# Expert-tile pipeline: four-way unrolled loop, four-deep input prefetch, and an extra stage before the down projection

A Trainium2 kernel in raw Bass, reviewed for correctness before it was run.

## The reference

~~~python
import numpy as np
import jax
import jax.numpy as jnp
def _softmax(x, axis=-1):
    return jax.nn.softmax(x, axis=axis)
def _gelu(x):
    return jax.nn.gelu(x, approximate=True)
def _silu(x):
    return jax.nn.silu(x)
def _sigmoid(x):
    return jax.nn.sigmoid(x)
def _layernorm(x, axis=-1, eps=1e-05):
    m = jnp.mean(x, axis=axis, keepdims=True)
    v = jnp.var(x, axis=axis, keepdims=True)
    return (x - m) / jnp.sqrt(v + eps)
def _scatter_add(tgt, idx, src, axis=0):
    return tgt.at[idx].add(src)
def _segment_sum(src, seg, n):
    return jax.ops.segment_sum(src, seg, n)
kernel_name = 'mk_xattn_ffn_d1_seqx_r4_c86462'
def setup_inputs(seed: int=0):
    np.random.seed(seed)
    _w = jnp.asarray
    def _rec_inputs():
        import jax
        import jax.numpy as jnp
        _rk = jax.random.key(seed)
        x = -0.0002928 + 1 * jax.random.normal(jax.random.fold_in(_rk, 1), (128, 128, 256), jnp.float32)
        _lenS = 128 - jax.random.randint(jax.random.fold_in(_rk, 7), (128,), 0, max(1, 128 // 4) + 1, jnp.int32)
        _lenS2 = 128 - jax.random.randint(jax.random.fold_in(_rk, 8), (128,), 0, max(1, 128 // 4) + 1, jnp.int32)
        _ctx_1024P = jax.random.normal(jax.random.fold_in(_rk, 11), (128, 16, 256), jnp.float32)
        _ctx_1024c = jax.random.dirichlet(jax.random.fold_in(_rk, 511), 0.3 * jnp.ones((16,), jnp.float32), (128, 128))
        _ctx_1024t = jnp.einsum('bsk,bkd->bsd', _ctx_1024c, _ctx_1024P)
        _ctx_1024t = _ctx_1024t * jax.lax.rsqrt(jnp.mean(jnp.square(_ctx_1024t)) + 1e-12) * 0.953939
        ctx_1024 = -1.39393e-06 + 0.999914 * (_ctx_1024t + 0.3 * jax.random.normal(jax.random.fold_in(_rk, 611), (128, 128, 256), jnp.float32))
        return (x, ctx_1024)
    x, ctx_1024 = _rec_inputs()
    def _L0_xattn_setup():
        import jax, jax.numpy as jnp
        import numpy as np
        B, T, D, H = (2, 512, 256, 16)
        DH = D // H
        key = jax.random.key(seed)
        ks = jax.random.split(key, 11)
        s = 1.0 / np.sqrt(D)
        return {'q': jax.random.normal(ks[0], (B, T, D), jnp.float32), 'k': jax.random.normal(ks[1], (B, T, D), jnp.float32), 'v': jax.random.normal(ks[2], (B, T, D), jnp.float32), 'wq_w': jax.random.normal(ks[3], (D, D), jnp.float32) * s, 'wq_b': jnp.zeros((D,), jnp.float32), 'wk_w': jax.random.normal(ks[4], (D, D), jnp.float32) * s, 'wk_b': jnp.zeros((D,), jnp.float32), 'wv_w': jax.random.normal(ks[5], (D, D), jnp.float32) * s, 'wv_b': jnp.zeros((D,), jnp.float32), 'wo_w': jax.random.normal(ks[6], (D, D), jnp.float32) * s, 'wo_b': jnp.zeros((D,), jnp.float32)}
    _L0_xattn_all = _L0_xattn_setup()
    _L0_xattn_in = {k: v for k, v in _L0_xattn_all.items() if k in ('wq_w', 'wq_b', 'wk_w', 'wk_b', 'wv_w', 'wv_b', 'wo_w', 'wo_b')}
    del _L0_xattn_all
    def _L0_ffn_setup():
        import jax, jax.numpy as jnp
        import numpy as np
        B, S, D = (2, 512, 256)
        I = 128
        E = 16
        TOP_K = 2
        def _mlp(x, wg, wu, wd):
            return jnp.einsum('bsi,id->bsd', jax.nn.silu(x @ wg) * (x @ wu), wd)
        key = jax.random.key(seed)
        ks = jax.random.split(key, 10)
        sc_d = 1.0 / np.sqrt(D)
        sc_i = 1.0 / np.sqrt(I)
        return {'x': jax.random.normal(ks[0], (B, S, D), dtype=jnp.float32), 'gate_w': jax.random.normal(ks[1], (D, E), dtype=jnp.float32) * sc_d, 'gate_b': jnp.zeros((E,), dtype=jnp.float32), 'shared_wg': jax.random.normal(ks[2], (D, I), dtype=jnp.float32) * sc_d, 'shared_wu': jax.random.normal(ks[3], (D, I), dtype=jnp.float32) * sc_d, 'shared_wd': jax.random.normal(ks[4], (I, D), dtype=jnp.float32) * sc_i, 'experts_wg': jax.random.normal(ks[5], (E, D, I), dtype=jnp.float32) * sc_d, 'experts_wu': jax.random.normal(ks[6], (E, D, I), dtype=jnp.float32) * sc_d, 'experts_wd': jax.random.normal(ks[7], (E, I, D), dtype=jnp.float32) * sc_i}
    _L0_ffn_all = _L0_ffn_setup()
    _L0_ffn_in = {k: v for k, v in _L0_ffn_all.items() if k in ('gate_w', 'gate_b', 'shared_wg', 'shared_wu', 'shared_wd', 'experts_wg', 'experts_wu', 'experts_wd')}
    del _L0_ffn_all
    return {'x': x, 'ctx_1024': ctx_1024, 'L0_xattn_wq_w': _L0_xattn_in['wq_w'], 'L0_xattn_wq_b': _L0_xattn_in['wq_b'], 'L0_xattn_wk_w': _L0_xattn_in['wk_w'], 'L0_xattn_wk_b': _L0_xattn_in['wk_b'], 'L0_xattn_wv_w': _L0_xattn_in['wv_w'], 'L0_xattn_wv_b': _L0_xattn_in['wv_b'], 'L0_xattn_wo_w': _L0_xattn_in['wo_w'], 'L0_xattn_wo_b': _L0_xattn_in['wo_b'], 'L0_ffn_gate_w': _L0_ffn_in['gate_w'], 'L0_ffn_gate_b': _L0_ffn_in['gate_b'], 'L0_ffn_shared_wg': _L0_ffn_in['shared_wg'], 'L0_ffn_shared_wu': _L0_ffn_in['shared_wu'], 'L0_ffn_shared_wd': _L0_ffn_in['shared_wd'], 'L0_ffn_experts_wg': _L0_ffn_in['experts_wg'], 'L0_ffn_experts_wu': _L0_ffn_in['experts_wu'], 'L0_ffn_experts_wd': _L0_ffn_in['experts_wd']}
def reference(x, ctx_1024, L0_xattn_wq_w, L0_xattn_wq_b, L0_xattn_wk_w, L0_xattn_wk_b, L0_xattn_wv_w, L0_xattn_wv_b, L0_xattn_wo_w, L0_xattn_wo_b, L0_ffn_gate_w, L0_ffn_gate_b, L0_ffn_shared_wg, L0_ffn_shared_wu, L0_ffn_shared_wd, L0_ffn_experts_wg, L0_ffn_experts_wu, L0_ffn_experts_wd):
    import jax
    import jax.numpy as jnp
    def _L0_xattn_ref(q, k, v, wq_w, wq_b, wk_w, wk_b, wv_w, wv_b, wo_w, wo_b):
        import jax, jax.numpy as jnp
        import numpy as np
        B, T, D, H = (2, 512, 256, 16)
        DH = D // H
        b, t, d = q.shape
        wq = (q @ wq_w.T + wq_b).reshape(b, t, H, DH)
        wk = (k @ wk_w.T + wk_b).reshape(b, t, H, DH)
        wv = (v @ wv_w.T + wv_b).reshape(b, t, H, DH)
        scores = jnp.einsum('bthd,bshd->bhts', wq, wk) / jnp.sqrt(jnp.float32(DH))
        probs = jax.nn.softmax(scores, axis=-1)
        attn = jnp.einsum('bhts,bshd->bthd', probs, wv)
        attn = attn.reshape(b, t, d)
        return attn @ wo_w.T + wo_b
    def _L0_ffn_ref(x, gate_w, gate_b, shared_wg, shared_wu, shared_wd, experts_wg, experts_wu, experts_wd):
        import jax, jax.numpy as jnp
        import numpy as np
        B, S, D = (2, 512, 256)
        I = 128
        E = 16
        TOP_K = 2
        def _mlp(x, wg, wu, wd):
            return jnp.einsum('bsi,id->bsd', jax.nn.silu(x @ wg) * (x @ wu), wd)
        router_logits = jax.nn.sigmoid(x @ gate_w + gate_b)
        expert_values, expert_indices = jax.lax.top_k(router_logits, k=TOP_K)
        expert_values = expert_values / jnp.sum(expert_values, axis=-1, keepdims=True)
        hg = jnp.einsum('bsd,edi->bsei', x, experts_wg)
        hu = jnp.einsum('bsd,edi->bsei', x, experts_wu)
        all_outputs = jnp.einsum('bsei,eid->bsed', jax.nn.silu(hg) * hu, experts_wd)
        selected = jnp.take_along_axis(all_outputs, expert_indices[..., None], axis=2)
        expert_weighted = jnp.sum(expert_values[..., None] * selected, axis=2)
        return x + _mlp(x, shared_wg, shared_wu, shared_wd) + expert_weighted
    x = x + _L0_xattn_ref(_layernorm(x, axis=-1), ctx_1024, ctx_1024, L0_xattn_wq_w, L0_xattn_wq_b, L0_xattn_wk_w, L0_xattn_wk_b, L0_xattn_wv_w, L0_xattn_wv_b, L0_xattn_wo_w, L0_xattn_wo_b)
    x = x + _L0_ffn_ref(_layernorm(x, axis=-1), L0_ffn_gate_w, L0_ffn_gate_b, L0_ffn_shared_wg, L0_ffn_shared_wu, L0_ffn_shared_wd, L0_ffn_experts_wg, L0_ffn_experts_wu, L0_ffn_experts_wd)
    return x
_drawn_inputs = setup_inputs
def setup_inputs(seed=0):
    import zlib
    import numpy as np
    out = dict(_drawn_inputs(seed))
    spreads = {'L0_xattn_wq_b': (0.0, 0.1),
     'L0_xattn_wk_b': (0.0, 0.1),
     'L0_xattn_wv_b': (0.0, 0.1),
     'L0_xattn_wo_b': (0.0, 0.1),
     'L0_ffn_gate_b': (0.0, 0.1)}
    factors = {}
    for name, (base, spread) in spreads.items():
        noise = np.random.default_rng([zlib.crc32(name.encode()), seed]).standard_normal(out[name].shape)
        drawn = base * np.exp(spread * noise) if base else spread * noise
        out[name] = jnp.asarray(drawn.astype(out[name].dtype))
    for name, factor in factors.items():
        out[name] = (out[name] * factor).astype(out[name].dtype)
    return out
~~~

## The kernel before

This version passed the check below.

Parts that the change does not touch are left out, as marked.

~~~python
import concourse.bass as bass
from concourse import mybir
from contextlib import ExitStack
fp32 = mybir.dt.float32
fp16 = mybir.dt.float16
bf16 = mybir.dt.bfloat16
u32 = mybir.dt.uint32
i32 = mybir.dt.int32
ALU = mybir.AluOpType
ACT = mybir.ActivationFunctionType
AX = mybir.AxisListType
P = 128
H, DH = 16, 16
TOP_K = 2
LN_EPS = 1e-5
SIGMOID_ONE = 17.5
class Batch:
    def __init__(self, pair, offset, batches):
        self.pair, self.offset, self.batches = pair, offset, batches
        self.number = pair * 2 + offset
        self.slot = offset % 2
    def before(self, n):
        return Batch(self.pair, self.offset - n, self.batches)
    def exists(self):
        return not isinstance(self.number, int) or 0 <= self.number < self.batches
def after(engine, signal, batch, each=1):
    if batch.exists():
        engine.wait_ge(signal, batch.pair * (2 * each) + (batch.offset + 1) * each)
def landed(engine, signals, batch):
    if batch.exists():
        engine.wait_ge(signals[batch.slot], batch.pair * 16 + (batch.offset // 2 + 1) * 16)
def after_first(engine, *events):
    for signal, batch in events:
        if batch.exists():
            after(engine, signal, batch)
            return
def for_all_steps(engine, batches, depth, step):
    for i in range(4):
        step(Batch(0, i, batches))
    with engine.Fori(2, batches // 2 - 1) as pair:
        for u in range(2):
            step(Batch(pair, u, batches))
    for i in range(batches - 2, batches + depth):
        step(Batch(0, i, batches))
def xattn_moe_kernel(nc, x, ctx_in, wq_t, wq_b, wk_t, wk_b, wv_t, wv_b, wo_t, wo_b,
                     gate_w, gate_b, shared_gu, shared_d, experts_gu, experts_d, out):
    TOKENS, D = x.shape
    BATCHES = TOKENS // P
    E = gate_w.shape[1]
    I = shared_d.shape[0]
    DC = D // P
    HC = 4
    REGION = TOKENS
    TILES = TOP_K * TOKENS // P + E
    TC = -(-TILES // P)
    TABLE_STEPS = 16
    xs_dram = nc.dram_tensor("expert_in", [E * REGION, D], fp32).ap()
    ys_dram = nc.dram_tensor("expert_out", [TILES * P, D], fp32).ap()
    base_dram = nc.dram_tensor("without_experts", [TOKENS, D], fp32).ap()
    with ExitStack() as stack:
        def sb(name, shape, dt=fp32):
            return stack.enter_context(nc.sbuf_tensor(name, shape, dt))
        def pb(name, shape, dt=fp32):
            return stack.enter_context(nc.psum_tensor(name, shape, dt))
        def sem(name):
            return stack.enter_context(nc.semaphore(name))
# ... lines 67 to 73 left out
        sd_sb = sb("sd_sb", [P, D])
        eg_sb = sb("eg_sb", [P, E, DC, 2 * I])
        ed_sb = sb("ed_sb", [P, E, D])
        bias_row = sb("bias_row", [1, 2, D])
        bias_rep = sb("bias_rep", [1, 2, HC * P])
# ... lines 79 to 162 left out
        tile_iota = sb("tile_iota", [P, TC])
        last_tile = sb("last_tile", [P, 1])
        per_tile = sb("per_tile", [P, 3, TC, E])
        sums = sb("sums", [P, 3, TC])
        table_col = sb("table_col", [P, 2, TC])
        expert_tab = sb("expert_tab", [1, TC * P], i32)
        row_tab = sb("row_tab", [1, TC * P], i32)
        zeros = sb("zeros", [P, D])
        gate_sum = sb("gate_sum", [P, BATCHES])
        xe = two("xe", [P, D])
        xe_t = two("xe_t", [P, DC, P])
        te = two("te", [P, I])
        ge = two("ge", [P, I])
        he = two("he", [P, I])
        he_t = two("he_t", [P, P])
        ye = two("ye", [P, D])
        out_row = sb("out_row", [P, BATCHES * TOP_K], u32)
        gather_row = two("gather_row", [P, TOP_K], u32)
        first = two("first", [P, D])
# ... lines 182 to 201 left out
        ps_o = b5[:, :].rearrange("p (c r w) -> p c r w", c=HC, r=4)
        pe_xe = [ps_s[:, n, 0:D].rearrange("p (c t) -> p c t", c=DC) for n in range(2)]
        pe_gu = [ps_s[:, 2 + n, 0:2 * I] for n in range(2)]
        pe_h = [b4[:, 0:P], b5[:, 0:P]]
        pe_y = [b6[:, 0:D], b7[:, 0:D]]
        w_in, w_in2 = sem("w_in"), sem("w_in2")
        consts, bias_split, bias_in, setup_v, setup_pe, setup_done = (
            sem(n) for n in ("consts", "bias_split", "bias_in", "setup_v", "setup_pe", "setup_done"))
        setup_p = sem("setup_p")
        zeroed = sem("zeroed")
        x_in = [sem(f"x_in{n}") for n in range(2)]
        c_in = [sem(f"c_in{n}") for n in range(2)]
        base_out = [sem(f"base_out{n}") for n in range(2)]
        names = """stats1_done mv1_done ve1_done rstd1_done xn_done x_res_done
            xc_turned xc_kept q_made q_hi_done q_done k_made k_hi_done k_lo_done v_made v_done
            scores_made max_taken max_hi_done max_lo_done max_turned max_kept shifted_made
            probs_done pv_made pv_kept o_turned rec_done o_done
            ot_made ot_kept wo_made x1_done stats2_done mv2_done ve2_done rstd2_done xn2_done
            x2_turned x2_kept gu_made biased_done key_done topv_done topi_done expert_done
            chosen_done chosen_bf_done tanh_done gate_exp act_done h_done rank_made seen_done
            rank_done rank2_done slotf_done slot_done h_turned h_kept sd_made base_done
            both_done sent counted table tables_turned tables_kept shift_done gate_done
            xe_turned xe_kept ge_made te_done ge_done he_done he_turned he_kept ye_made ye_done
            gather_row_done gather_stood part_done gates_done total_done""".split()
        S = {n: sem(n) for n in names}
        xe_in, ye_out, first_in, second_in, rest_in, total_out = (
            [sem(f"{name}{n}") for n in range(2)]
            for name in ("xe_in", "ye_out", "first_in", "second_in", "rest_in", "total_out"))
        block = stack.enter_context(nc.Block())
        def rows(dram, batch):
            return dram[bass.ds(batch.number * P, P), :]
        @block.sync
        def _(sp):
            chunked = lambda w: w.rearrange("(c p) n -> p c n", p=P)
            for dst, src in ((wq_plain[:], chunked(wq_t)), (wk_plain[:], chunked(wk_t)),
                             (bias_row[:, 0, :], wq_b), (bias_row[:, 1, :], wk_b),
                             (wv_sb[:], chunked(wv_t)), (wo_sb[:], chunked(wo_t)),
# ... lines 239 to 246 left out
            for e in range(E):
                sp.dma_start(xs_dram[e * REGION:e * REGION + P, :], zeros[:]).then_inc(zeroed, 16)
            sp.wait_ge(bias_split, 5)
            for n in range(3):
                sp.dma_start(bias3[n:n + 1, :, :], bias_parts[:, n, :, :]).then_inc(bias_in, 16)
            sp.dma_start(eg_sb[:], experts_gu.rearrange("e (c p) n -> p e c n", p=P)).then_inc(w_in2, 16)
            sp.dma_start(ed_sb[:], experts_d.rearrange("e p n -> p e n")).then_inc(w_in2, 16)
            def step(i):
                b = i.before(-1)
                if b.exists():
# ... lines 257 to 263 left out
                if b.exists():
                    after(sp, S["x_res_done"], i)
                    after(sp, S["xn_done"], i)
                    sp.dma_start(x_sb[b.slot][:], rows(x, b)).then_inc(x_in[b.slot], 16)
            for_all_steps(sp, BATCHES, 2, step)
            for n in range(2):
                sp.wait_ge(base_out[n], BATCHES // 2 * 16)
            sp.wait_ge(S["sent"], 32 * BATCHES)
            sp.wait_ge(S["tables_kept"], 2)
            def tile_step(i):
                if i.exists():
                    after(sp, S["xe_turned"], i.before(2))
                    row = sp.value_load(row_tab[0:1, bass.ds(i.number, 1)], min_val=0,
                                        max_val=E * REGION - P)
                    sp.dma_start(xe[i.slot][:], xs_dram[bass.ds(row, P), :]).then_inc(xe_in[i.slot], 16)
                o = i.before(3)
                if o.exists():
                    after(sp, S["ye_done"], o)
                    sp.dma_start(rows(ys_dram, o), ye[o.slot][:]).then_inc(ye_out[o.slot], 16)
            for_all_steps(sp, TILES, 3, tile_step)
            def last_step(i):
                if i.exists():
                    after(sp, S["part_done"], i.before(2))
                    sp.dma_start(rest[i.slot][:], rows(base_dram, i)).then_inc(rest_in[i.slot], 16)
                o = i.before(1)
                if o.exists():
                    after(sp, S["total_done"], o)
                    sp.dma_start(rows(out, o), total[o.slot][:]).then_inc(total_out[o.slot], 16)
            for_all_steps(sp, BATCHES, 1, last_step)
            for n in range(2):
                sp.wait_ge(total_out[n], BATCHES // 2 * 16)
        @block.gpsimd
        def _(pool):
            g = nc.gpsimd
            def stand(b, signal):
                after(pool, signal, b.before(2))
                g.tensor_tensor(spare_pool[b.slot][:], minus_half[:], minus_half[:],
                                ALU.add).then_inc(signal, 1)
            g.iota(col_iota[:], pattern=[[1, P]], base=0, channel_multiplier=0,
                   allow_small_or_imprecise_dtypes=True)
# ... lines 304 to 319 left out
            g.memset(ones_e[:], 1.0).then_inc(consts, 1)
            pool.wait_ge(consts, 2)
            def norm_pow(b, source, target, ready, free, done):
                after(pool, ready, b)
                after(pool, free, b.before(2))
                g.tensor_tensor(target[b.slot][:], source[b.slot][:], minus_half[:],
                                ALU.pow).then_inc(done, 1)
            def scatter_free(b, k):
                if k == 0 and isinstance(b.number, int) and b.number == 0:
                    pool.wait_ge(zeroed, 16 * E)
                after(pool, S["slot_done"], b)
                if k:
                    pool.wait_ge(S["sent"], b.pair * 64 + b.offset * 32 + 16)
                else:
                    after(pool, S["sent"], b.before(1), 32)
            def scatter(b, k):
                g.indirect_dma_start(
                    xs_dram[:, :], bass.IndirectOffsetOnAxis(ap=slot_int[b.slot][:, k:k + 1], axis=0),
                    xn2[b.slot][:], None).then_inc(S["sent"], 16)
            norm_pow(Batch(0, 0, BATCHES), ve1, rstd1, S["ve1_done"], S["xn_done"], S["rstd1_done"])
            def step(i):
                b = i.before(2)
                if b.exists():
# ... lines 343 to 349 left out
                if i.exists():
                    if isinstance(i.number, int) and i.number == 0:
                        pool.wait_ge(setup_done, 1)
                    landed(pool, x_in, i)
                    after(pool, S["x1_done"], i.before(2))
                    g.tensor_tensor(x_res[i.slot][:], x_sb[i.slot][:], attn_bias[:],
                                    ALU.add).then_inc(S["x_res_done"], 1)
# ... lines 357 to 359 left out
                if b.exists():
                    after(pool, S["xn2_done"], b)
                    after(pool, S["base_done"], b.before(2))
                    g.tensor_tensor(both[b.slot][:], x1[b.slot][:], xn2[b.slot][:],
                                    ALU.add).then_inc(S["both_done"], 1)
                    scatter_free(b, 0)
                    after(pool, S["rank_made"], b)
                    after(pool, S["seen_done"], b.before(1))
                    g.tensor_tensor(seen[:], seen[:], chosen_bf[b.slot][:],
                                    ALU.add).then_inc(S["seen_done"], 1)
                    scatter(b, 0)
            for_all_steps(pool, BATCHES, 2, step)
            scatter_free(Batch(0, BATCHES - 1, BATCHES), 1)
            scatter(Batch(0, BATCHES - 1, BATCHES), 1)
            pool.wait_ge(S["shift_done"], 4 * E + 2)
            for n in range(2):
                pool.wait_ge(ye_out[n], TILES // 2 * 16)
            def last_step(i):
                if not i.exists():
                    return
                landed(pool, first_in, i.before(2))
                landed(pool, second_in, i.before(2))
                g.tensor_copy(gather_row[i.slot][:], out_row[:, bass.ds(i.number * TOP_K, TOP_K)]
                              ).then_inc(S["gather_row_done"], 1)
                after(pool, S["gather_row_done"], i)
                after(pool, S["total_done"], i.before(2))
                stand(i, S["gather_stood"])
                for k, (dst, signal) in enumerate(((first, first_in), (second, second_in))):
                    g.indirect_dma_start(dst[i.slot][:], None, ys_dram[:, :], bass.IndirectOffsetOnAxis(
                        ap=gather_row[i.slot][:, k:k + 1], axis=0)).then_inc(signal[i.slot], 16)
            for_all_steps(pool, BATCHES, 0, last_step)
        @block.scalar
        def _(act):
            a = nc.scalar
            def copy(dst, src):
                return a.activation(dst, src, ACT.Copy)
            act.wait_ge(setup_v, 1)
            def step(i):
# ... lines 398 to 410 left out
                if s.exists():
                    after(act, S["max_turned"], s)
                    after(act, S["shifted_made"], s.before(2), 4)
                    copy(max_t[s.slot][:], ps_mt).then_inc(S["max_kept"], 1)
                if i.exists():
                    after(act, S["k_made"], i)
                    after(act, S["shifted_made"], i.before(2), 4)
                    copy(k_hi[i.slot][:].rearrange("p c t -> p (c t)"), ps_k).then_inc(S["k_hi_done"], 1)
                if o.exists():
                    after(act, S["x2_turned"], o)
                    after(act, S["gu_made"], o.before(2))
                    copy(xn2_t[o.slot][:], ps_x2).then_inc(S["x2_kept"], 1)
                def exps(r):
                    act.wait_ge(S["shifted_made"], s.pair * 8 + s.offset * 4 + r + 1)
                    after(act, S["pv_made"], s.before(2))
                    a.activation(probs[s.slot][:, r, :, :], ps_s[:, r, :].rearrange("p (c t) -> p c t", c=HC),
                                 ACT.Exp, scale=DH ** -0.5).then_inc(S["probs_done"], 1)
                if s.exists():
                    exps(0)
                    exps(1)
                if o.exists():
                    after(act, S["biased_done"], o)
                    after(act, S["act_done"], o.before(2))
# ... lines 434 to 443 left out
                if o.exists():
                    after(act, S["topv_done"], o)
                    a.activation(gate_all[:, bass.ds(o.number, 1), :], top_v[o.slot][:, 0:TOP_K].rearrange("p (a b) -> p a b", a=1),
                                 ACT.Exp, scale=-1.0).then_inc(S["gate_exp"], 1)
                if s.exists():
# ... lines 449 to 451 left out
                if o.exists():
                    after(act, S["h_turned"], o)
                    after(act, S["sd_made"], o.before(2))
                    copy(h_t[o.slot][:], ps_h).then_inc(S["h_kept"], 1)
            for_all_steps(act, BATCHES, 2, step)
            def tile_step(i):
                t, h = i.before(1), i.before(2)
                if i.exists():
                    after(act, S["xe_turned"], i)
                    after(act, S["ge_made"], i.before(2))
                    copy(xe_t[i.slot][:], pe_xe[i.slot]).then_inc(S["xe_kept"], 1)
                if t.exists():
                    after(act, S["ge_made"], t)
                    after(act, S["ge_done"], t.before(2))
                    a.activation(te[t.slot][:], pe_gu[t.slot][:, 0:I], ACT.Tanh, scale=0.5
                                 ).then_inc(S["te_done"], 1)
            for_all_steps(act, TILES, 3, tile_step)
        @block.vector
        def _(dve):
            v = nc.vector
            def stand(slot):
                v.memset(spare_dve[slot][:], 0.0)
            dve.wait_ge(consts, 1)
            v.tensor_copy(row_iota[:], row_int[:])
            v.tensor_scalar(row_int2[:, 0:1], row_int[:], 3, None, ALU.bitwise_and)
            v.tensor_scalar(row_int2[:, 1:2], row_int[:], 4, 1, ALU.logical_shift_right,
                            ALU.bitwise_and).then_inc(setup_v, 1)
            dve.wait_ge(setup_v, 1)
            v.tensor_copy(row_mod4[:], row_int2[:, 0:1])
            v.tensor_copy(low_half[:], row_int2[:, 1:2])
            v.tensor_scalar(ident[:], col_iota[:], row_iota[:, 0:1], None, ALU.is_equal)
            v.tensor_scalar(ident_bf[:], col_iota[:], row_iota[:, 0:1], None, ALU.is_equal)
            v.tensor_scalar(earlier[:], col_iota[:], row_iota[:, 0:1], None,
                            ALU.is_gt).then_inc(setup_v, 1)
            dve.wait_ge(setup_v, 2)
            for c in range(HC):
                v.tensor_scalar(pick[:, c, :], row_mod4[:, 0:1].to_broadcast([P, P]), float(c),
                                None, ALU.is_equal)
            dve.wait_ge(w_in, 16 * 12)
            rep = lambda t: t.rearrange("p c (h w) -> p c h w", w=DH).unsqueeze(3).to_broadcast([P, DC, H, 2, DH])
# ... lines 492 to 515 left out
            def stats_of(b, source, ready, stats, mv, ve, sems, free_mv, free_ve):
                if isinstance(ready, list):
                    landed(dve, ready, b)
                else:
                    after(dve, ready, b)
                v.bn_stats(stats[b.slot][:], source[b.slot][:]).then_inc(S[sems[0]], 1)
# ... lines 522 to 527 left out
                v.tensor_scalar_add(ve[b.slot][:], mv[b.slot][:, 1:2], LN_EPS).then_inc(S[sems[2]], 1)
            def normalise(b, source, target, mv, rstd, ready, done, free, each=1):
                after(dve, ready, b)
                after(dve, free, b.before(2), each)
                v.tensor_scalar(target[b.slot][:], source[b.slot][:], mv[b.slot][:, 0:1],
                                rstd[b.slot][:, 0:1], ALU.subtract, ALU.mult).then_inc(done, 1)
            def stats_x(b):
                stats_of(b, x_sb, x_in, stats1, mv1, ve1, ("stats1_done", "mv1_done", "ve1_done"),
                         S["xn_done"], S["rstd1_done"])
            def normalise_x(b):
                normalise(b, x_sb, xn, mv1, rstd1, S["rstd1_done"], S["xn_done"], S["xc_turned"])
            stats_x(Batch(0, 0, BATCHES))
            normalise_x(Batch(0, 0, BATCHES))
            def step(i):
                s, o, n = i.before(1), i.before(2), i.before(-1)
                if s.exists():
                    for r in range(4):
                        dve.wait_ge(S["scores_made"], s.pair * 8 + s.offset * 4 + r + 1)
                        after(dve, S["max_lo_done"], s.before(2))
                        v.tensor_reduce(neg_max[s.slot][:, r, :], ps_s[:, r, :].rearrange("p (c t) -> p c t", c=HC),
                                        axis=AX.X, op=ALU.max, negate=True).then_inc(S["max_taken"], 1)
                    after(dve, S["max_taken"], s, 4)
                    after(dve, S["max_turned"], s.before(2))
                    v.tensor_copy(max_parts[s.slot][:, :, 0:HC], neg_max[s.slot][:]).then_inc(S["max_hi_done"], 1)
                    after(dve, S["max_hi_done"], s)
                    v.tensor_tensor(max_parts[s.slot][:, :, HC:2 * HC], neg_max[s.slot][:],
                                    max_parts[s.slot][:, :, 0:HC], ALU.subtract).then_inc(S["max_lo_done"], 1)
# ... lines 555 to 561 left out
                if i.exists():
                    after(dve, S["q_hi_done"], i)
                    after(dve, S["shifted_made"], i.before(2), 4)
                    v.tensor_tensor(q_sb[i.slot][:].rearrange("p c t -> p (c t)"), ps_q, q_hi[i.slot][:],
                                    ALU.subtract).then_inc(S["q_done"], 1)
                if o.exists():
                    normalise(o, x1, xn2, mv2, rstd2, S["rstd2_done"], S["xn2_done"], S["sent"], 32)
                if n.exists():
                    stats_x(n)
                if i.exists():
                    after(dve, S["k_hi_done"], i)
                    after(dve, S["shifted_made"], i.before(2), 4)
                    v.tensor_tensor(k_lo[i.slot][:].rearrange("p c t -> p (c t)"), ps_k,
                                    k_hi[i.slot][:].rearrange("p c t -> p (c t)"),
# ... lines 576 to 669 left out
            dve.wait_ge(S["tables_turned"], 1)
            v.tensor_copy(expert_tab[:], b6[0:1, 0:TC * P])
            v.tensor_copy(row_tab[:], b7[0:1, 0:TC * P]).then_inc(S["tables_kept"], 2)
            link(v.tensor_tensor(out_shift[:, 0:E], tiles_end[:], tiles[:], ALU.subtract))
# ... lines 674 to 683 left out
            for n in range(2 * E):
                at = (slice(None), n % 2, slice(n // 2, n // 2 + 1))
                dve.wait_ge(S["shift_done"], 2 * n + 1)
                v.tensor_scalar(shift_part[:], slots, edge[at], jump[at], ALU.is_ge, ALU.mult).then_inc(S["shift_done"], 1)
# ... lines 688 to 696 left out
            dve.wait_ge(S["gate_done"], 2)
            v.tensor_tensor(gate_sum[:], gate_all[:, :, 0], gate_all[:, :, 1], ALU.add).then_inc(S["gate_done"], 1)
            dve.wait_ge(S["gate_done"], 3)
            v.reciprocal(gate_sum[:], gate_sum[:]).then_inc(S["gate_done"], 1)
            dve.wait_ge(S["gate_done"], 4)
            v.tensor_tensor(gate_all[:], gate_all[:], gate_sum[:].unsqueeze(2).to_broadcast([P, BATCHES, TOP_K]),
                            ALU.mult).then_inc(S["gate_done"], 1)
            dve.wait_ge(S["gate_done"], 5)
            def tile_step(i):
                t, h = i.before(1), i.before(2)
                if h.exists():
                    after(dve, S["he_turned"], h)
                    after(dve, S["ye_made"], h.before(2))
                    v.tensor_copy(he_t[h.slot][:], pe_h[h.slot]).then_inc(S["he_kept"], 1)
                if t.exists():
                    after(dve, S["te_done"], t)
                    v.scalar_tensor_tensor(ge[t.slot][:], te[t.slot][:], 1.0, pe_gu[t.slot][:, 0:I],
                                           ALU.add, ALU.mult).then_inc(S["ge_done"], 1)
                    after(dve, S["ge_done"], t)
                    after(dve, S["he_turned"], t.before(2))
                    v.scalar_tensor_tensor(he[t.slot][:], ge[t.slot][:], 0.5, pe_gu[t.slot][:, I:2 * I],
                                           ALU.mult, ALU.mult).then_inc(S["he_done"], 1)
                if h.exists():
                    after(dve, S["ye_made"], h)
                    landed(dve, ye_out, h.before(2))
                    v.tensor_copy(ye[h.slot][:], pe_y[h.slot]).then_inc(S["ye_done"], 1)
            for_all_steps(dve, TILES, 3, tile_step)
            def last_step(i):
                if not i.exists():
                    return
                after(dve, S["total_done"], i.before(2))
                stand(i.slot)
                v.tensor_copy(gates[i.slot][:], gate_all[:, bass.ds(i.number, 1), :].rearrange("p a b -> p (a b)")
                              ).then_inc(S["gates_done"], 1)
                after(dve, S["gates_done"], i)
                landed(dve, first_in, i)
                landed(dve, rest_in, i)
                v.scalar_tensor_tensor(part[i.slot][:], first[i.slot][:], gates[i.slot][:, 0:1], rest[i.slot][:],
                                       ALU.mult, ALU.add).then_inc(S["part_done"], 1)
                after(dve, S["part_done"], i)
                landed(dve, second_in, i)
                landed(dve, total_out, i.before(2))
                v.scalar_tensor_tensor(total[i.slot][:], second[i.slot][:], gates[i.slot][:, 1:2], part[i.slot][:],
                                       ALU.mult, ALU.add).then_inc(S["total_done"], 1)
            for_all_steps(dve, BATCHES, 0, last_step)
        @block.tensor
        def _(pe):
            t = nc.tensor
            def mm(dst, left, right, first=True, last=True, shared=False):
                return t.matmul(dst, left, right, start=first, stop=last, skip_group_check=shared)
            pe.wait_ge(w_in, 16 * 12)
            pe.wait_ge(setup_p, 4)
            pe.wait_ge(setup_v, 2)
            for c in range(DC):
                mm(b4[:, 0:D], bv_rep[:, c, :], wo_sb[:, c, :], c == 0, False)
            mm(b4[:, 0:D], ones_row[:], wo_b_row[:], False, True)
            mm(b5[:, 0:E], ones_row[:], gate_b_row[:]).then_inc(setup_pe, 1)
            pe.wait_ge(setup_done, 1)
            pe.wait_ge(bias_in, 48)
            def step(i):
                s, o = i.before(1), i.before(2)
                if s.exists():
# ... lines 759 to 761 left out
                    for c in range(HC):
                        for k in (k_hi, k_lo):
                            for r in range(4):
                                g = slice(32 * r, 32 * r + 32)
                                m = mm(ps_s[:, r, c * P:(c + 1) * P], q_sb[s.slot][g, c, :], k[s.slot][g, c, :],
                                       c == 0 and k is k_hi, k is k_lo, True)
                                if c == HC - 1 and k is k_lo:
                                    m.then_inc(S["scores_made"], 1)
                if o.exists():
                    after(pe, S["o_done"], o)
                    after_first(pe, (S["base_done"], o.before(1)), (S["v_done"], i.before(1)),
                                (S["max_kept"], s.before(1)))
                    for c in range(DC):
                        m = t.transpose(ps_ot[:, c, :], o_sb[o.slot][:, c * P:(c + 1) * P], ident[:])
                    m.then_inc(S["ot_made"], 1)
                if i.exists():
                    after(pe, S["xn_done"], i)
                    landed(pe, c_in, i)
                    after_first(pe, (S["o_done"], o), (S["rank_done"], o.before(1)),
                                (S["k_lo_done"], i.before(1)))
                    for c in range(DC):
                        t.transpose(ps_xc[:, c, :], xn[i.slot][:, c * P:(c + 1) * P], ident[:])
                    for c in range(DC):
                        m = t.transpose(ps_xc[:, DC + c, :], c_sb[i.slot][:, c * P:(c + 1) * P], ident[:])
                    m.then_inc(S["xc_turned"], 1)
                if o.exists():
# ... lines 788 to 816 left out
                if s.exists():
                    after(pe, S["max_kept"], s)
                    for c in range(HC):
                        for n in range(3):
                            for r in range(4):
# ... lines 822 to 826 left out
                                if c == HC - 1 and n == 2:
                                    m.then_inc(S["shifted_made"], 1)
                if o.exists():
                    after(pe, S["x2_kept"], o)
# ... lines 831 to 834 left out
                if i.exists():
                    after(pe, S["max_kept"], s)
                    for c in range(DC):
                        m = mm(ps_v, xc_t[i.slot][:, DC + c, :], wv_sb[:, c, :], c == 0, c == DC - 1)
                    m.then_inc(S["v_made"], 1)
                if o.exists():
                    after(pe, S["chosen_bf_done"], o)
                    after(pe, S["seen_done"], o.before(1))
                    after_first(pe, (S["k_lo_done"], i), (S["o_done"], o))
                    mm(ps_rank, earlier[:], chosen_bf[o.slot][:], True, False)
                    mm(ps_rank, ones_bf[:], seen[:], False, True).then_inc(S["rank_made"], 1)
                if s.exists():
                    after(pe, S["probs_done"], s, 4)
                    after(pe, S["v_done"], s)
                    after(pe, S["x2_kept"], o)
                    for c in range(HC):
                        for r in range(4):
                            g = slice(32 * r, 32 * r + 32)
                            m = mm(ps_pv[g, c, :], v_sb[s.slot][:, 4 * c + r, :], probs[s.slot][:, r, c, :])
                    m.then_inc(S["pv_made"], 1)
                if o.exists():
                    after(pe, S["h_done"], o)
                    t.transpose(ps_h, h_sb[o.slot][:], ident[:]).then_inc(S["h_turned"], 1)
                    after(pe, S["h_kept"], o)
                    after_first(pe, (S["v_done"], i), (S["max_kept"], s), (S["ot_kept"], o))
                    mm(ps_sd, h_t[o.slot][:], sd_sb[:]).then_inc(S["sd_made"], 1)
                if s.exists():
                    after(pe, S["pv_kept"], s)
                    after_first(pe, (S["rank_done"], o), (S["k_lo_done"], i))
                    for c in range(HC):
                        m = t.transpose(b5[:, c * P:(c + 1) * P], o_un[s.slot][:, c, :], ident[:])
                    m.then_inc(S["o_turned"], 1)
            for_all_steps(pe, BATCHES, 2, step)
            pe.wait_ge(S["seen_done"], BATCHES)
            pe.wait_ge(S["o_done"], BATCHES)
            mm(b5[:, 0:E], ones_bf[:], seen[:]).then_inc(S["counted"], 1)
            pe.wait_ge(S["table"], TABLE_STEPS)
            pe.wait_ge(S["pv_kept"], BATCHES)
            pe.wait_ge(S["h_kept"], BATCHES)
            for n, table in enumerate((b6, b7)):
                for c in range(TC):
                    m = mm(table[0:1, c * P:(c + 1) * P], table_col[:, n, c:c + 1], ident[:])
            m.then_inc(S["tables_turned"], 1)
            pe.wait_ge(w_in2, 32)
            pe.wait_ge(S["tables_kept"], 2)
            pe.wait_ge(S["base_done"], BATCHES)
            def tile_step(i):
                t, h = i.before(1), i.before(2)
                if h.exists():
                    after(pe, S["he_done"], h)
                    after(pe, S["he_kept"], h.before(2))
                    tr = nc.tensor.transpose(pe_h[h.slot], he[h.slot][:], ident[:])
                    tr.then_inc(S["he_turned"], 1)
                if i.exists():
                    landed(pe, xe_in, i)
                    after(pe, S["xe_kept"], i.before(2))
                    for c in range(DC):
                        m = nc.tensor.transpose(pe_xe[i.slot][:, c, :], xe[i.slot][:, c * P:(c + 1) * P], ident[:])
                    m.then_inc(S["xe_turned"], 1)
                if t.exists():
                    e = pe.value_load(expert_tab[0:1, bass.ds(t.number, 1)], min_val=0, max_val=E - 1)
                    after(pe, S["xe_kept"], t)
                    after(pe, S["he_done"], t.before(2))
                    for c in range(DC):
                        m = mm(pe_gu[t.slot], xe_t[t.slot][:, c, :],
                               eg_sb[:, bass.ds(e, 1), c, :].rearrange("p a n -> p (a n)"), c == 0, c == DC - 1)
                    m.then_inc(S["ge_made"], 1)
                if h.exists():
                    e = pe.value_load(expert_tab[0:1, bass.ds(h.number, 1)], min_val=0, max_val=E - 1)
                    after(pe, S["he_kept"], h)
                    after(pe, S["ye_done"], h.before(2))
                    mm(pe_y[h.slot], he_t[h.slot][:], ed_sb[:, bass.ds(e, 1), :].rearrange("p a n -> p (a n)")
                       ).then_inc(S["ye_made"], 1)
            for_all_steps(pe, TILES, 3, tile_step)
def kernel(**inputs):
    import numpy as np
    import concourse.bacc as bacc
    from concourse.bass_utils import run_bass_kernel_spmd
    a = {name: np.asarray(value) for name, value in inputs.items()}
    x = a["x"]
    rows = lambda n: a[n].reshape(1, -1)
    turned = lambda n: np.ascontiguousarray(a[n].T)
    D = x.shape[-1]
# ... lines 918 to 931 left out
    operands = [nc.dram_tensor(name, value.shape, fp32, kind="ExternalInput").ap() for name, value in arrays.items()]
    out = nc.dram_tensor("out", (x.shape[0] * x.shape[1], D), fp32, kind="ExternalOutput").ap()
    xattn_moe_kernel(nc, *operands, out)
    result = run_bass_kernel_spmd(nc, [arrays], core_ids=[0])
    return result.results[0]["out"].reshape(x.shape)
~~~

## The change

The loop over the 272 expert tiles is unrolled by four instead of two. Its input buffer `xe` and semaphores `xe_in` grow to four slots, so the sync engine can fetch rows further ahead. On the tensor engine, both expert-index loads move to the head of each step and the down projection runs three tiles behind the input transpose, so each engine finds its operands ready. `Batch`, `after`, `landed` and `for_all_steps` take the unroll factor as a parameter, and the hand-written wait values are rewritten through `after(..., nth)`.

~~~diff
--- before.py
+++ after.py
@@ -14,35 +14,40 @@
 TOP_K = 2
 LN_EPS = 1e-5
 SIGMOID_ONE = 17.5
 class Batch:
-    def __init__(self, pair, offset, batches):
-        self.pair, self.offset, self.batches = pair, offset, batches
-        self.number = pair * 2 + offset
+    def __init__(self, turn, offset, batches, unroll=2):
+        self.turn, self.offset, self.batches, self.unroll = turn, offset, batches, unroll
+        self.number = turn * unroll + offset
         self.slot = offset % 2
+        self.slot4 = offset % 4
     def before(self, n):
-        return Batch(self.pair, self.offset - n, self.batches)
+        return Batch(self.turn, self.offset - n, self.batches, self.unroll)
     def exists(self):
         return not isinstance(self.number, int) or 0 <= self.number < self.batches
-def after(engine, signal, batch, each=1):
+def after(engine, signal, batch, each=1, nth=None):
     if batch.exists():
-        engine.wait_ge(signal, batch.pair * (2 * each) + (batch.offset + 1) * each)
+        nth = each if nth is None else nth
+        engine.wait_ge(signal, batch.turn * (batch.unroll * each) + batch.offset * each + nth)
 def landed(engine, signals, batch):
     if batch.exists():
-        engine.wait_ge(signals[batch.slot], batch.pair * 16 + (batch.offset // 2 + 1) * 16)
+        n = len(signals)
+        engine.wait_ge(signals[batch.offset % n],
+                       batch.turn * (batch.unroll // n * 16) + (batch.offset // n + 1) * 16)
 def after_first(engine, *events):
     for signal, batch in events:
         if batch.exists():
             after(engine, signal, batch)
             return
-def for_all_steps(engine, batches, depth, step):
-    for i in range(4):
-        step(Batch(0, i, batches))
-    with engine.Fori(2, batches // 2 - 1) as pair:
-        for u in range(2):
-            step(Batch(pair, u, batches))
-    for i in range(batches - 2, batches + depth):
-        step(Batch(0, i, batches))
+def for_all_steps(engine, batches, depth, step, unroll=2):
+    peeled = 2 * unroll
+    for i in range(peeled):
+        step(Batch(0, i, batches, unroll))
+    with engine.Fori(peeled // unroll, batches // unroll - 1) as turn:
+        for u in range(unroll):
+            step(Batch(turn, u, batches, unroll))
+    for i in range(batches - unroll, batches + depth):
+        step(Batch(0, i, batches, unroll))
 def xattn_moe_kernel(nc, x, ctx_in, wq_t, wq_b, wk_t, wk_b, wv_t, wv_b, wo_t, wo_b,
                      gate_w, gate_b, shared_gu, shared_d, experts_gu, experts_d, out):
     TOKENS, D = x.shape
     BATCHES = TOKENS // P
@@ -168,9 +173,9 @@
         expert_tab = sb("expert_tab", [1, TC * P], i32)
         row_tab = sb("row_tab", [1, TC * P], i32)
         zeros = sb("zeros", [P, D])
         gate_sum = sb("gate_sum", [P, BATCHES])
-        xe = two("xe", [P, D])
+        xe = [sb(f"xe{n}", [P, D]) for n in range(4)]
         xe_t = two("xe_t", [P, DC, P])
         te = two("te", [P, I])
         ge = two("ge", [P, I])
         he = two("he", [P, I])
@@ -223,11 +228,12 @@
             both_done sent counted table tables_turned tables_kept shift_done gate_done
             xe_turned xe_kept ge_made te_done ge_done he_done he_turned he_kept ye_made ye_done
             gather_row_done gather_stood part_done gates_done total_done""".split()
         S = {n: sem(n) for n in names}
-        xe_in, ye_out, first_in, second_in, rest_in, total_out = (
+        xe_in = [sem(f"xe_in{n}") for n in range(4)]
+        ye_out, first_in, second_in, rest_in, total_out = (
             [sem(f"{name}{n}") for n in range(2)]
-            for name in ("xe_in", "ye_out", "first_in", "second_in", "rest_in", "total_out"))
+            for name in ("ye_out", "first_in", "second_in", "rest_in", "total_out"))
         block = stack.enter_context(nc.Block())
         def rows(dram, batch):
             return dram[bass.ds(batch.number * P, P), :]
         @block.sync
@@ -271,17 +277,17 @@
             sp.wait_ge(S["sent"], 32 * BATCHES)
             sp.wait_ge(S["tables_kept"], 2)
             def tile_step(i):
                 if i.exists():
-                    after(sp, S["xe_turned"], i.before(2))
+                    after(sp, S["xe_turned"], i.before(4))
                     row = sp.value_load(row_tab[0:1, bass.ds(i.number, 1)], min_val=0,
                                         max_val=E * REGION - P)
-                    sp.dma_start(xe[i.slot][:], xs_dram[bass.ds(row, P), :]).then_inc(xe_in[i.slot], 16)
-                o = i.before(3)
+                    sp.dma_start(xe[i.slot4][:], xs_dram[bass.ds(row, P), :]).then_inc(xe_in[i.slot4], 16)
+                o = i.before(6)
                 if o.exists():
                     after(sp, S["ye_done"], o)
                     sp.dma_start(rows(ys_dram, o), ye[o.slot][:]).then_inc(ye_out[o.slot], 16)
-            for_all_steps(sp, TILES, 3, tile_step)
+            for_all_steps(sp, TILES, 6, tile_step, 4)
             def last_step(i):
                 if i.exists():
                     after(sp, S["part_done"], i.before(2))
                     sp.dma_start(rest[i.slot][:], rows(base_dram, i)).then_inc(rest_in[i.slot], 16)
@@ -328,9 +334,9 @@
                 if k == 0 and isinstance(b.number, int) and b.number == 0:
                     pool.wait_ge(zeroed, 16 * E)
                 after(pool, S["slot_done"], b)
                 if k:
-                    pool.wait_ge(S["sent"], b.pair * 64 + b.offset * 32 + 16)
+                    after(pool, S["sent"], b, 32, 16)
                 else:
                     after(pool, S["sent"], b.before(1), 32)
             def scatter(b, k):
                 g.indirect_dma_start(
@@ -420,9 +426,9 @@
                     after(act, S["x2_turned"], o)
                     after(act, S["gu_made"], o.before(2))
                     copy(xn2_t[o.slot][:], ps_x2).then_inc(S["x2_kept"], 1)
                 def exps(r):
-                    act.wait_ge(S["shifted_made"], s.pair * 8 + s.offset * 4 + r + 1)
+                    after(act, S["shifted_made"], s, 4, r + 1)
                     after(act, S["pv_made"], s.before(2))
                     a.activation(probs[s.slot][:, r, :, :], ps_s[:, r, :].rearrange("p (c t) -> p c t", c=HC),
                                  ACT.Exp, scale=DH ** -0.5).then_inc(S["probs_done"], 1)
                 if s.exists():
@@ -464,9 +470,9 @@
                     after(act, S["ge_made"], t)
                     after(act, S["ge_done"], t.before(2))
                     a.activation(te[t.slot][:], pe_gu[t.slot][:, 0:I], ACT.Tanh, scale=0.5
                                  ).then_inc(S["te_done"], 1)
-            for_all_steps(act, TILES, 3, tile_step)
+            for_all_steps(act, TILES, 3, tile_step, 4)
         @block.vector
         def _(dve):
             v = nc.vector
             def stand(slot):
@@ -541,9 +547,9 @@
             def step(i):
                 s, o, n = i.before(1), i.before(2), i.before(-1)
                 if s.exists():
                     for r in range(4):
-                        dve.wait_ge(S["scores_made"], s.pair * 8 + s.offset * 4 + r + 1)
+                        after(dve, S["scores_made"], s, 4, r + 1)
                         after(dve, S["max_lo_done"], s.before(2))
                         v.tensor_reduce(neg_max[s.slot][:, r, :], ps_s[:, r, :].rearrange("p (c t) -> p c t", c=HC),
                                         axis=AX.X, op=ALU.max, negate=True).then_inc(S["max_taken"], 1)
                     after(dve, S["max_taken"], s, 4)
@@ -702,9 +708,9 @@
             v.tensor_tensor(gate_all[:], gate_all[:], gate_sum[:].unsqueeze(2).to_broadcast([P, BATCHES, TOP_K]),
                             ALU.mult).then_inc(S["gate_done"], 1)
             dve.wait_ge(S["gate_done"], 5)
             def tile_step(i):
-                t, h = i.before(1), i.before(2)
+                t, h, d = i.before(1), i.before(2), i.before(3)
                 if h.exists():
                     after(dve, S["he_turned"], h)
                     after(dve, S["ye_made"], h.before(2))
                     v.tensor_copy(he_t[h.slot][:], pe_h[h.slot]).then_inc(S["he_kept"], 1)
@@ -715,13 +721,13 @@
                     after(dve, S["ge_done"], t)
                     after(dve, S["he_turned"], t.before(2))
                     v.scalar_tensor_tensor(he[t.slot][:], ge[t.slot][:], 0.5, pe_gu[t.slot][:, I:2 * I],
                                            ALU.mult, ALU.mult).then_inc(S["he_done"], 1)
-                if h.exists():
-                    after(dve, S["ye_made"], h)
-                    landed(dve, ye_out, h.before(2))
-                    v.tensor_copy(ye[h.slot][:], pe_y[h.slot]).then_inc(S["ye_done"], 1)
-            for_all_steps(dve, TILES, 3, tile_step)
+                if d.exists():
+                    after(dve, S["ye_made"], d)
+                    landed(dve, ye_out, d.before(2))
+                    v.tensor_copy(ye[d.slot][:], pe_y[d.slot]).then_inc(S["ye_done"], 1)
+            for_all_steps(dve, TILES, 3, tile_step, 4)
             def last_step(i):
                 if not i.exists():
                     return
                 after(dve, S["total_done"], i.before(2))
@@ -741,8 +747,9 @@
             for_all_steps(dve, BATCHES, 0, last_step)
         @block.tensor
         def _(pe):
             t = nc.tensor
+            t_ = nc.tensor.transpose
             def mm(dst, left, right, first=True, last=True, shared=False):
                 return t.matmul(dst, left, right, start=first, stop=last, skip_group_check=shared)
             pe.wait_ge(w_in, 16 * 12)
             pe.wait_ge(setup_p, 4)
@@ -878,35 +885,36 @@
             pe.wait_ge(w_in2, 32)
             pe.wait_ge(S["tables_kept"], 2)
             pe.wait_ge(S["base_done"], BATCHES)
             def tile_step(i):
-                t, h = i.before(1), i.before(2)
-                if h.exists():
-                    after(pe, S["he_done"], h)
-                    after(pe, S["he_kept"], h.before(2))
-                    tr = nc.tensor.transpose(pe_h[h.slot], he[h.slot][:], ident[:])
-                    tr.then_inc(S["he_turned"], 1)
+                t, h, d = i.before(1), i.before(2), i.before(3)
+                if t.exists():
+                    e_t = pe.value_load(expert_tab[0:1, bass.ds(t.number, 1)], min_val=0, max_val=E - 1)
+                if d.exists():
+                    e_d = pe.value_load(expert_tab[0:1, bass.ds(d.number, 1)], min_val=0, max_val=E - 1)
                 if i.exists():
                     landed(pe, xe_in, i)
                     after(pe, S["xe_kept"], i.before(2))
                     for c in range(DC):
-                        m = nc.tensor.transpose(pe_xe[i.slot][:, c, :], xe[i.slot][:, c * P:(c + 1) * P], ident[:])
+                        m = t_(pe_xe[i.slot][:, c, :], xe[i.slot4][:, c * P:(c + 1) * P], ident[:])
                     m.then_inc(S["xe_turned"], 1)
                 if t.exists():
-                    e = pe.value_load(expert_tab[0:1, bass.ds(t.number, 1)], min_val=0, max_val=E - 1)
                     after(pe, S["xe_kept"], t)
                     after(pe, S["he_done"], t.before(2))
                     for c in range(DC):
                         m = mm(pe_gu[t.slot], xe_t[t.slot][:, c, :],
-                               eg_sb[:, bass.ds(e, 1), c, :].rearrange("p a n -> p (a n)"), c == 0, c == DC - 1)
+                               eg_sb[:, bass.ds(e_t, 1), c, :].rearrange("p a n -> p (a n)"), c == 0, c == DC - 1)
                     m.then_inc(S["ge_made"], 1)
                 if h.exists():
-                    e = pe.value_load(expert_tab[0:1, bass.ds(h.number, 1)], min_val=0, max_val=E - 1)
-                    after(pe, S["he_kept"], h)
-                    after(pe, S["ye_done"], h.before(2))
-                    mm(pe_y[h.slot], he_t[h.slot][:], ed_sb[:, bass.ds(e, 1), :].rearrange("p a n -> p (a n)")
+                    after(pe, S["he_done"], h)
+                    after(pe, S["he_kept"], h.before(2))
+                    t_(pe_h[h.slot], he[h.slot][:], ident[:]).then_inc(S["he_turned"], 1)
+                if d.exists():
+                    after(pe, S["he_kept"], d)
+                    after(pe, S["ye_done"], d.before(2))
+                    mm(pe_y[d.slot], he_t[d.slot][:], ed_sb[:, bass.ds(e_d, 1), :].rearrange("p a n -> p (a n)")
                        ).then_inc(S["ye_made"], 1)
-            for_all_steps(pe, TILES, 3, tile_step)
+            for_all_steps(pe, TILES, 3, tile_step, 4)
 def kernel(**inputs):
     import numpy as np
     import concourse.bacc as bacc
     from concourse.bass_utils import run_bass_kernel_spmd
~~~

## The check

The check is the build for the chip, then a run in the instruction-level simulator with its race detector on. The run must end, and the outputs must be finite and agree with the reference within bounds. The ways it can end:

A. it passes
B. a data race: two accesses to the same memory (SBUF, PSUM or DRAM) that nothing orders, a PSUM bank conflict among them
C. a semaphore race: a wait that different increments can meet, or an increment or clear that is not ordered with a wait and can change what the wait sees
D. deadlock or hang: instructions wait on each other for ever, whether the build finds the cycle, the simulator stops, or the run times out
E. NaN or inf turns up in an output or on the way
F. wrong values: finite, but they differ from the reference by more than the check allows
G. a read of memory that was never written or still holds another tile's data, or an access out of bounds
H. the build refuses the kernel: no space, an operand or instruction that the hardware rules do not allow, or a check of the builder such as low-precision accumulation
I. the chip stops the program with an error

## The review, before the run

Sizes: BATCHES = 128, TILES = 256 + 16 = 272, TC = 3.

**Loop coverage.** With unroll 4, `peeled` is 8. The loop is `Fori(2, 67)`, covering tiles 8 to 267, and the tail starts at 268. 272 divides by 4, so nothing is skipped or repeated. SP has depth 6, so its last step is 277 and its last store is tile 271. PE, ACT and DVE have depth 3 and end at step 274, where `d` is 271. The smallest index in a loop body is 8 − 6 = 2, so the unconditional `exists()` for register numbers is right. Unroll 2 gives the old ranges.

**Wait values.**
- `after` gives turn·4·each + offset·each + nth, the old formula for unroll 2. The three rewritten waits (`sent`, `shifted_made`, `scores_made`) expand to the same numbers as before.
- `landed(pe, xe_in, i)` at turn 2 waits for 2·16 + 16 = 48, the third load of that slot. In the tail, tile 268 waits for 68·16 on slot 0, which is 68 loads.
- `landed(dve, ye_out, d.before(2))` at turn 2, u = 0 concerns tile 3. The value is 2·32 + (−5//2 + 1)·16 = 32 on slot 1, its second store. Floor division and modulo treat negative offsets correctly.
- Pool's `TILES // 2 * 16` on each `ye_out` still matches 136 stores per slot.

**Buffers.**
- `xe[slot4]`: SP refills after `xe_turned` of `i.before(4)`, and PE reads after `landed`. Only one load per `xe_in` semaphore is in flight.
- `xe_t`: ACT writes after `ge_made` of `i.before(2)`; PE reads after `xe_kept`.
- `he`: DVE writes after `he_turned` of `t.before(2)`.
- `he_t`: DVE writes after `ye_made` of `h.before(2)`. That wait still names the true last reader, although the reader now runs a step later.
- `ye`: DVE writes after the store two tiles earlier has landed; SP sends after `ye_done`. One store per semaphore is in flight.
- `ge`: DVE reuses it after waiting for `he_turned` of the preceding tile, which implies that both earlier `he` writes finished.

**PSUM.** `pe_xe` uses banks 0 and 1, `pe_gu` banks 2 and 3, `pe_h` is b4/b5 and `pe_y` is b6/b7. Each rewrite waits for its last reader: `xe_kept`, `he_done`, `he_kept`, `ye_done`. The tanh read of `pe_gu` is ordered through `te_done` into `he_done`. The two accumulating `pe_gu` matmuls stay adjacent.

**Deadlock.** This is the place to distrust, because SP now drains six steps late and PE and DVE were reordered.
- PE at step k waits for `xe_in(k)`, `xe_kept(k-2)`, `xe_kept(k-1)`, `he_done(k-3)`, `he_done(k-2)`, `he_kept(k-4)`, `he_kept(k-3)` and `ye_done(k-5)`. All come from ACT or DVE steps at most k−1, or from SP's load at step k.
- DVE at step k needs PE and ACT step k, and the store of tile k−5.
- SP issues that store at step k+1, after `xe_turned(k-3)` and `ye_done(k-5)`, which are PE step k−3 and DVE step k−2.
- SP's load for k needs only `xe_turned(k-4)`, behind `ye_done(k-7)` from the step before.

Every edge goes back in time. A two-slot `xe` with this late drain would be less comfortable, but four slots cover it.

**Expert registers.** `e_t` is loaded for `t` and `e_d` for `d`. Each is used in the same step under the same existence test. `expert_tab` is complete because PE waits for `tables_kept` first. Index bounds stay inside 384 entries. More loads are emitted, but at most two are live at once.

**Names.** Inside `tile_step`, `t` is a Batch, while `mm` closes over the outer `t` and `t_` is bound outside. All visible uses of `.pair` are gone; a use in an omitted line would break the build.

**Space.** `xe` grows by 2 KiB per partition and two semaphores are added, about 115 in all against the 256 on the core, of which some are reserved. The full SBUF total is not visible, which leaves a small risk.

**Numerics.** The arithmetic is unchanged.

Chances: A 89%, B 2%, C 1%, D 2%, E 0.5%, F 1.5%, G 0.5%, H 3%, I 0.5%.

Forecast: A

## The result

The version passed the check.

## Which parts matter

Each of these was run through the same check:

- the change without its part at lines 172 to 279 (from `xe = two("xe", [P, D])`) of the kernel before: was refused by the build ("IndexError: list index out of range /   line 747, in xattn_moe_kernel: @block.tensor /   line 915, in _: for_all_steps(pe, TILES, 3, tile_step, 4)")
- the change without its part at lines 283 to 424 (from `for_all_steps(sp, TILES, 3, tile_step)`) of the kernel before: was refused by the build ("IndexError: For AP AP { tensor: Py(0x7f08c6916200), offset: Int(0), ap: BoxedI64Pairs([[256, 34816], [1, 256]]), const_val: None, runtime_checks: RuntimeChecks(None), dep_tracking_offset: None }, index DynSlice for dimension 0 may be out of range: dim.start bounded by [Some(-256), 33536] may be negative. This range may be overly conservative - you can refine it with nc.s_assert_within/ge/le() /   line 289, in _: for_all_steps(sp, TILES, 3, tile_step) /   line 47, in for_all_steps: step(Batch(turn, u, batches, unroll))")

## Why

The result is a pass: the build, the race detector and the comparison with the reference all raised nothing. Two runs with a part left out show that the buffer count is tied to the slot index, and SP's loop parameters to its lag. The other points below come from reading the code, and the whole version's pass agrees with them.

**Slot count and slot index.** PE reads `xe[i.slot4][:, c * P:(c + 1) * P]`, so `xe` needs four tensors. With the part at lines 172 to 279 taken back, `xe` is two tensors again, and the build stopped with "IndexError: list index out of range" under PE's tile loop. The index `offset % 4` is fixed at build time for each unrolled copy. An unroll of 2 would give the loop body only slots 0 and 1. In `landed`, `batch.unroll // n * 16` would be zero with four semaphores, so the wait would stop growing with the turn (not run). The unroll of 4 makes both right: each turn adds one load per slot and 16 to each wait.

**Lag and peel.** SP's store is `o = i.before(6)`. With the loop call taken back to `for_all_steps(sp, TILES, 3, tile_step)`, the body starts at turn 2 with unroll 2. The smallest tile is then 2·2 − 6 = −2, and −2·128 = −256, the bound the build printed. The printed upper bound, 33536, is 262·128, from turn 134, which shows that the `Fori` end is exclusive. With unroll 4 the peel is 8 and the smallest tile in the body is 2. The depth of 6 runs SP to step 277, whose store is tile 271. A depth of 3 with a lag of 6 would end at step 274 and leave tiles 269 to 271 unstored, and Pool's wait on `ye_out` would never be met (not run).

**Refill of `xe`.** SP loads tile i after `after(sp, S["xe_turned"], i.before(4))`, and PE transposes it after `landed(pe, xe_in, i)`. Since `xe_turned(i-4)` itself follows the landing of that tile, each `xe_in` semaphore has one load in flight. Writing `i.before(2)` there would still be ordered but would waste the two new slots. A number above 4 would let a load overwrite unread rows (not run).

**Down projection one step later.** PE's matmul for tile d is step d + 3. `he_t` is rewritten only after `after(dve, S["ye_made"], h.before(2))`, which names the matmul itself, so the wait followed its reader. `e_t` and `e_d` are loaded for `t` and `d` in the same step that uses them. Using one register for both would pick a wrong expert wherever the two tiles' experts differ (not run).

**Progress.** In DVE step k, the `ye` copy of tile k−3 waits for the store of tile k−5. SP issues that store in step k+1, after its load of tile k+1, which waits for `xe_turned(k-3)`, and after `ye_done(k-5)`. Those are produced in PE step k−3 and DVE step k−2, both earlier in code order than the waiting copy. PE step k needs ACT and DVE results from steps up to k−1 only. No cycle closes.

**PSUM.** Each of `pe_xe`, `pe_gu`, `pe_h` and `pe_y` is rewritten only after its last reader, through `xe_kept`, `he_done`, `he_kept` and `ye_done` of two tiles earlier.

**Not settled.** No run varied the lag, the refill distance or the PE order alone. The pass does not show how much margin they have, nor whether the change is faster.

## On a chip

The Trainium skill's page "DMA: Bandwidth & Descriptors" says that two DMAs in flight on one semaphore can satisfy a wait before the first has fully landed. The code keeps one load in flight per `xe_in` and one store per `ye_out`, so this hazard is closed for them by reading. Nothing shown reports a run on a chip, so real overlap and timing there remain open.

## The review in hindsight

The forecast was right. The deciding step was writing PE, DVE and SP at step k as lists of tile numbers, which showed that the SP step with the late store waits for PE step k−3 and DVE step k−2, both before DVE step k. The coverage count gave smallest tile 2 and last store 271; the same count applied to the reverted loop call gives the bounds the build printed.

Two sentences were looser than the work behind them. "Every edge goes back in time" is not literally true: DVE step k waits for a store that SP issues in step k+1. It is safe because what SP needs to get there is earlier.

"A two-slot `xe` with this late drain would be less comfortable" was not worked out. With two slots the same SP step would wait for `xe_turned(k-1)`, from PE step k−1, which is also earlier. What the shown run proves about two slots is only that `slot4` indexes past them.

The space and omitted `.pair` doubts were properly left as small chances, and the pass closes them.

## What to carry to other kernels

When a loop's unroll changes, check that it is a multiple of every slot count indexed from the unrolled offset, and that the peel is at least the largest lag; here the build refused a peel shorter than the lag, and a slot index past the end of its list, while an unroll that is not a multiple of a slot count was not run on its own. Count the last trip too, so that the depth covers the lag and every store is issued. When a consumer moves to a later stage, list each engine's waits by tile number at one step, and check that whatever a forward wait rests on was produced earlier. Where a wait is to show that one particular DMA of a stream has landed, keep one DMA in flight per semaphore, as the Trainium skill's page "DMA: Bandwidth & Descriptors" advises.
